# A change to a kernel

A Trainium2 kernel in raw Bass. Each change is traced through the code before it is run; then its result is given, and at the end why.

## The inputs

From the reference program:

~~~python
kernel_name = 'mk_perceiver_d1_seqx_r2_258c3a'
~~~

The reference program's inputs, by name, type and shape:

~~~text
x: float32 [16, 64, 512]
ctx_1024: float32 [16, 1601, 512]
mask_BxSxS2_ik1: int32 [16, 64, 1601]
L0_xattn_gamma: float32 [512]
L0_xattn_beta: float32 [512]
L0_attn_W_qkv: float32 [1536, 512]
L0_attn_W_out: float32 [512, 512]
L0_ffn_router_w: float32 [8, 512]
L0_ffn_expert_w1: float32 [8, 2048, 512]
L0_ffn_expert_w2: float32 [8, 512, 2048]
~~~

## The kernel

This version passes the check below. Parts that the changes do not touch are left out, as marked.

~~~python
from contextlib import ExitStack
import concourse.bass as bass
from concourse import mybir
ALU = mybir.AluOpType
ACT = mybir.ActivationFunctionType
AX = mybir.AxisListType
F32 = mybir.dt.float32
F32R = mybir.dt.float32r
I32 = mybir.dt.int32
P = 128
BATCH, SEQ, D = 16, 64, 512
T = 1601
TILES = BATCH * SEQ // P
KC = D // P
BLK = 512
CHUNKS = -(-T // P)
T_REST = T - (CHUNKS - 1) * P
NBLK = -(-T // BLK)
EXPERTS, FFN = 8, 2048
FB = FFN // BLK
FC = FFN // P
WB, WBLK = 2 * FB, KC * BLK
# ... lines 23 to 25 left out
ROOM = TOKENS // P + 1
PLACES = EXPERTS * ROOM
ROW = 16
WIDTHS = (288, 320, 288, 272, 256, 248, 240, 240)
MORE = 15
WIDEST = max(WIDTHS)
KINDS = WIDTHS + (P,)
LAG = 2
RING = 4
UP_BANKS = 3
TURN = 7
# ... lines 37 to 43 left out
C_ID, C_TRI, C_ONE, C_ME, C_SPARE, C_EXP = 0, P, 2 * P, 3 * P, 3 * P + 1, 3 * P + 2
# ... lines 45 to 50 left out
RESTS = 3
LAST = TILES - 1
def fill_order():
# ... lines 54 to 56 left out
    for kind in ("xq", "rest0", "rest1", "qr"):
# ... lines 58 to 61 left out
    for kind in ("xq", "rest0", "rest1"):
        yield kind, 1, 0
    for r in range(1, TILES):
        for n in range(NBLK):
            yield "p", r - 1, n
        for kind, t in (("logit", r - 3), ("xn", r - 2), ("qr", r), ("rank", r - 3), ("g", r - 2), ("s", r - 2),
                        ("u", r - 2), ("pt", r - 2), ("out", r - 2), ("xq", r + 1), ("rest0", r + 1),
                        ("rest1", r + 1), ("xr", r - 2)):
            if 0 <= t < TILES:
# ... lines 71 to 80 stand in the diff
def by_act(kind, t, n):
    if kind == "xn":
# ... lines 83 to 85 left out
def filled_at(kind, t, n=0):
    return FILL[kind, t, n] + 1
def copied_at(kind, t, n=0):
    i = FILL[kind, t, n]
    return ACTS[i], ACTS[:i + 1].count(ACTS[i])
def bank_at(kind, t, n=0):
    return NBLK + FILL[kind, t, n] % BANKS
def bank_before(kind, t, n=0):
    i = FILL[kind, t, n]
    return copied_at(*FILLS[i - BANKS]) if i >= BANKS else None
def scored_at(j, blk):
    return j * (NBLK - 1) + blk + 1
def summed_at(j, blk):
    return j * NBLK + PV_ORDER.index(blk) + 1
class Steps:
    def __init__(self, engine, semaphore):
        self.engine, self.semaphore, self.before, self.n = engine, semaphore, 0, 0
# ... lines 103 to 106 left out
    def enter(self, turn, per_turn):
        self.start = self.before + self.n
        self.before, self.n, self.per_turn = turn * per_turn + self.start, 0, per_turn
    def leave(self, turns):
        assert self.n == self.per_turn, self.n
        self.before, self.n = self.start + turns * self.per_turn, 0
def tiles_in(width):
# ... lines 114 to 119 stand in the diff
PER_TURNED_TILE = [len(tiles_in(width)) * int(width > 2 * P) for width in KINDS]
class Window:
    def __init__(self, kind, turn=None):
# ... lines 123 to 129 stand in the diff
STATIC = [Window(kind) for kind in range(EXPERTS)]
def block_due(w, c):
    if c % 2:
        return None
    if c < 8:
        return w, 4 + c // 2
# ... lines 136 to 141 stand in the diff
    same = [v for v in STATIC[:w.kind] if not v.turned and (w.turned or v.par == w.par)]
    return same[-1].at(PER_TILE, len(same[-1].tiles)) if same else 0
def build(nc, x, ctx_in, ctx_turned, mask, gamma, beta, w_qkv, w_out, w_router, w1, w2, consts, acc):
    tokens_x = nc.dram_tensor("tokens_x", (TOKENS + P, D), F32, kind="Internal").ap()
    slots_m = nc.dram_tensor("slots_m", (PLACES * P, ROW), F32, kind="Internal").ap()
    with ExitStack() as stack:
        def sb(name, shape, dt=F32):
            return stack.enter_context(nc.sbuf_tensor(name, shape, dt))
        def sem(name):
            return stack.enter_context(nc.semaphore(name))
        res = sb("res", [P, TILES * D])
        cst = sb("cst", [P, C_END])
        small = sb("small", [P, 64])
        route = sb("route", [P, 1400])
        zeros = sb("zeros", [P, D])
# ... lines 157 to 164 stand in the diff
        yT = sb("yT", [P, KC, WIDEST])
# ... lines 166 to 174 stand in the diff
        hid = sb("hid", [P, 2, WIDEST])
        sb("arena_end", [P, 392])
        def view(at, *dims):
            n = 1
            for d in dims:
                n *= d
            a = arena[:, at:at + n]
            if len(dims) == 2:
                a = a.rearrange("p (a b) -> p a b", a=dims[0])
            if len(dims) == 3:
                a = a.rearrange("p (a b c) -> p a b c", a=dims[0], b=dims[1])
            return a
        ident = cst[:, C_ID:C_ID + P]
# ... lines 188 to 197 left out
        xn = arena[:, 4096:4608]
        xnT = view(4608, KC, P)
        gT = view(5120, KC, P)
        uu = arena[:, 5632:6144]
        xr = [arena[:, 6144 + i * D:6144 + (i + 1) * D] for i in range(2)]
        xrT = view(7168, KC, P)
# ... lines 204 to 206 left out
        mask_sb = arena[:, 8192:8192 + T].bitcast(I32)
        bound = arena[:, 9793:9793 + T]
        prob = arena[:, 11394:11394 + T]
# ... lines 210 to 215 stand in the diff
        probT = view(37888, CHUNKS, P)
        xqT = view(39552, KC, P)
        xq = arena[:, 40064:40064 + D]
# ... lines 219 to 222 left out
        rest = [view(42632 + i * 2 * D, 2, D) for i in range(RESTS)]
        yb = [yb_space[:, i * D:(i + 1) * D] for i in range(2)]
        xg = [rows_space[:, t, :] for t in range(3)]
        xT_parts = [[xT[:, par, part, :].rearrange("p (k t) -> p k t", k=KC) for part in range(2)] for par in range(2)]
# ... lines 227 to 231 left out
        var, half = small[:, 9:10], small[:, 18:19]
# ... lines 233 to 236 left out
        at = [0]
        def rt(*dims):
            n = dims[0] * (dims[1] if len(dims) == 2 else 1)
            a = route[:, at[0]:at[0] + n]
            at[0] += n
            return a.rearrange("p (a b) -> p a b", a=dims[0]) if len(dims) == 2 else a
        logit, logit2, tmp, rank = rt(EXPERTS), rt(EXPERTS), rt(EXPERTS), rt(EXPERTS)
# ... lines 244 to 247 left out
        cum = [rt(EXPERTS) for _ in range(TILES + 1)]
        best, low, posf, token = rt(TOP_K), rt(1), rt(TOP_K), rt(1)
        ratio = [rt(1) for _ in range(2)]
# ... lines 251 to 257 stand in the diff
        order_f, count_p, over, lots, base = (rt(EXPERTS) for _ in range(5))
        step_order, step_base, ends = rt(EXPERTS), rt(EXPERTS), rt(EXPERTS + 1)
        over_i, lots_i = rt(EXPERTS).bitcast(I32), rt(EXPERTS).bitcast(I32)
# ... lines 261 to 264 left out
        more_e, more_at = rt(MORE).bitcast(I32), rt(MORE).bitcast(I32)
        assert at[0] <= 1400
        ps = stack.enter_context(nc.psum_tensor("ps", [P, 8 * BLK], F32))
        def bank(i, n=1):
            return ps[:, i * BLK:(i + n) * BLK]
# ... lines 270 to 275 stand in the diff
        v_own, p_own = sem("v_own"), sem("p_own")
        xq_ready = sem("xq_ready")
        filled = sem("filled")
        copied = {True: sem("copied_by_act"), False: sem("copied_by_dve")}
        scored = sem("scored")
# ... lines 281 to 284 left out
        pv_block = sem("pv_block")
# ... lines 286 to 300 left out
        order_ready, more_ready = sem("order_ready"), sem("more_ready")
        row_steps = sem("row_steps")
        m_here = sem("m_here")
        x_here = [sem(f"x_here{t}") for t in range(3)]
        raw_here = [sem(f"raw_here{j}") for j in range(WB)]
        w_high_ready, w_ready = sem("w_high_ready"), sem("w_ready")
        x_turned, x_high_ready, x_ready = sem("x_turned"), sem("x_high_ready"), sem("x_ready")
        up_done, gelu_done = sem("up_done"), sem("gelu_done")
        h_high_ready, h_ready = sem("h_high_ready"), sem("h_ready")
# ... lines 310 to 316 stand in the diff
        def load_block(eng, e, j):
            w, n = (w2, j // 2) if j % 2 else (w1, j // 2)
            eng.dma_start(w_raw[j], w[bass.ds(e, 1), :, n * WBLK:(n + 1) * WBLK].rearrange("o p n -> p (o n)")
                          ).then_inc(raw_here[j], 16)
        def wait_past(eng, semaphore, value):
            if not isinstance(value, int) or value > 0:
                eng.wait_ge(semaphore, value)
        def tile_of(j):
            return res[:, j * D:(j + 1) * D]
        def runs(j):
            return 0 <= j < TILES
        def carry_waits(dve):
            dve.memset(small[:, 20:21], 0.0)
        def carry_pool_waits(pool, own, column=22):
# ... lines 331 to 335 left out
        def wait_copied(eng, kind, t, n=0):
            act, count = copied_at(kind, t, n)
            eng.wait_ge(copied[act], count)
# ... lines 339 to 350 stand in the diff
                for b in range(2):
                    sp.dma_start(rest[p % RESTS][0:T_REST, b, :], ctx_in[2 * p + b, (CHUNKS - 1) * P:T, :]
                                 ).then_inc(rest_here[p % RESTS], 16)
            def load_turned(p, blk):
                if p >= 1:
                    sp.wait_ge(scored, scored_at(p - 1, blk))
# ... lines 357 to 363 left out
            def store_sum(t):
                act, count = copied_at("out", t)
                sp.wait_ge(copied[act], count)
                sp.dma_start(acc[t * P:(t + 1) * P, :], tile_of(t)).then_inc(acc_set, 16)
            def store_token(t):
                sp.wait_ge(xn2_ready, t + 1)
                sp.dma_start(tokens_x[t * P:(t + 1) * P, :], xr[t % 2]).then_inc(x_out[t % 2], 16)
            sp.dma_start(res[:, 0:D], x[0:P, :]).then_inc(x_in, 16)
            sp.dma_start(raw_q, w_qkv[:, 0:WBLK].rearrange("p (k h) -> p k h", k=KC)).then_inc(wq_in, 16)
            sp.dma_start(raw_k, w_qkv[:, WBLK:2 * WBLK].rearrange("p (k h) -> p k h", k=KC)).then_inc(wk_in, 16)
# ... lines 374 to 380 left out
            sp.dma_start(raw_v, w_qkv[:, 2 * WBLK:].rearrange("p (k h) -> p k h", k=KC)).then_inc(wv_in, 16)
# ... lines 382 to 385 left out
            sp.dma_start(slots_m.rearrange("(p s) d -> p s d", p=P), nobody).then_inc(zero_out, 16)
            sp.dma_start(tokens_x[TOKENS:TOKENS + P, :], zeros[:]).then_inc(zero_out, 16)
            sp.dma_start(acc[TOKENS:TOKENS + P, :], zeros[:]).then_inc(acc_set, 16)
# ... lines 389 to 397 left out
            for r in range(1, TILES):
                if runs(r + 1):
# ... lines 400 to 419 stand in the diff
                store_token(t)
            sp.wait_ge(acc_set, 16 * (TILES + 1))
            for par in range(2):
                sp.wait_ge(x_out[par], 16 * (TILES // 2))
            sp.wait_ge(order_ready, 1)
            for w in STATIC[1:]:
                e = sp.value_load(order_i[0:1, w.kind:w.kind + 1], min_val=0, max_val=EXPERTS - 1)
                before = STATIC[w.kind - 1]
                for f in range(FB):
                    sp.wait_ge(up_done, before.at(PER_CHUNK, 4 * f + 4))
                    load_block(sp, e, 2 * f)
                    sp.wait_ge(down_done, before.at(PER_CHUNK, 4 * f + 4))
# ... lines 432 to 445 stand in the diff
            def bounds(p):
                pool.wait_ge(mask_in, p * 16 + 16)
# ... lines 448 to 450 left out
                pool.tensor_scalar(bound, mask_sb, 0, MASKED - LIMIT, ALU.is_equal, ALU.mult).then_inc(bound_ready, 1)
            def add_bias(j):
                pool.wait_ge(xq_ready, j + 1)
                carry_pool_waits(pool, own)
                pool.tensor_tensor(tile_of(j), tile_of(j), bet, ALU.add).then_inc(biased, 1)
# ... lines 456 to 460 left out
            def send(t):
                par = t % 2
# ... lines 463 to 470 left out
            pool.iota(row_no, pattern=[[1, PLACES]], base=0, channel_multiplier=PLACES).then_inc(row_counted, 1)
# ... lines 472 to 485 left out
            for t in range(LAST - 2, TILES):
                send(t)
# ... lines 488 to 511 stand in the diff
            pool.wait_ge(order_ready, 1)
            for w in STATIC[1:]:
                fetch(w, pool.value_load(row_i[0:1, w.kind:w.kind + 1], min_val=0, max_val=(EXPERTS - 1) * ROOM * P))
                if w.kind == 2:
# ... lines 516 to 534 stand in the diff
            def open_fill(kind, t, n=0):
                if (prev := bank_before(kind, t, n)) is not None:
# ... lines 537 to 539 left out
            def turn_weights(kind, raw, hc):
                o = open_fill(kind, 0, hc)
                for k in range(KC):
                    mm = pe.transpose(o[:, k * P:(k + 1) * P], raw[:, k, hc * P:(hc + 1) * P], ident)
                mm.then_inc(filled, 1)
            def fold(kind, left, right):
                for m in range(KC):
                    o = open_fill(kind, 0, m)
                    for hc in range(KC):
                        mm = pe.matmul(o, left[:, hc, m * P:(m + 1) * P], right[:, hc, :],
                                       start=(hc == 0), stop=(hc == KC - 1))
                    mm.then_inc(filled, 1)
            def turn_rows(kind, t, rows):
                o = open_fill(kind, t)
                for k in range(KC):
                    mm = pe.transpose(o[:, k * P:(k + 1) * P], rows[:, k * P:(k + 1) * P], ident)
                mm.then_inc(filled, 1)
# ... lines 557 to 559 left out
            def turn_rest(p):
                pe.wait_ge(rest_here[p % RESTS], p // RESTS * 32 + 32)
                for b in range(2):
# ... lines 563 to 566 left out
                    mm.then_inc(filled, 1)
            def scores(p, blk):
# ... lines 569 to 573 left out
                for k in range(KC):
                    for b in range(2):
                        mm = pe.matmul(bank(blk)[64 * b:64 * b + 64, :], xqT[:, k, 64 * b:64 * b + 64],
                                       ctxT[blk][:, b, k, :], start=(k == 0), stop=(k == KC - 1))
                mm.then_inc(scored, 1)
            def rest_scores(p):
                wait_copied(pe, "rest1", p)
                o = open_fill("qr", p)
                for k in range(KC):
                    for b in range(2):
                        mm = pe.matmul(o[64 * b:64 * b + 64, 0:T_REST], xqT[:, k, 64 * b:64 * b + 64],
                                       ctxT_rest[:, b, k, :], start=(k == 0), stop=(k == KC - 1))
                mm.then_inc(filled, 1)
            def turn_prob(j):
                pe.wait_ge(exp_done, j + 1)
                for n, blk in enumerate(PV_ORDER):
                    o = open_fill("p", j, n)
                    for c in range(4 * blk, min(4 * blk + 4, CHUNKS)):
                        m = P if c < CHUNKS - 1 else T_REST
                        rows = prob_by_row[:, blk, c % 4, :] if blk < NBLK - 1 else prob[:, c * P:T]
                        mm = pe.transpose(o[0:m, (c % 4) * P:(c % 4 + 1) * P], rows, ident)
                    mm.then_inc(filled, 1)
            def sums(j, blk):
                n = PV_ORDER.index(blk)
# ... lines 598 to 604 stand in the diff
                chunks = range(4 * blk, min(4 * blk + 4, CHUNKS))
# ... lines 606 to 612 stand in the diff
                mm.then_inc(pv_block, 1)
            def turn_first(t):
                pe.wait_ge(xn_ready, t + 1)
                turn_rows("xn", t, xn)
            def keys(t):
                wait_copied(pe, "xn", t)
                o = open_fill("g", t)
                for hc in range(KC):
                    for k in range(KC):
                        mm = pe.matmul(o[:, hc * P:(hc + 1) * P], scores_w[:, k, hc * P:(hc + 1) * P], xnT[:, k, :],
                                       start=(k == 0), stop=(k == KC - 1))
                mm.then_inc(filled, 1)
            def own_scores(t):
                wait_copied(pe, "g", t)
                o = open_fill("s", t)
                for k in range(KC):
                    mm = pe.matmul(o[:, 0:P], gT[:, k, :], xnT[:, k, :], start=(k == 0), stop=(k == KC - 1))
                mm.then_inc(filled, 1)
            def values(t):
                wait_copied(pe, "xn", t)
                o = open_fill("u", t)
                for k in range(KC):
                    mm = pe.matmul(o, xnT[:, k, :], values_w[:, k, :], start=(k == 0), stop=(k == KC - 1))
                mm.then_inc(filled, 1)
            def turn_own_probs(t):
                wait_copied(pe, "s", t)
                o = open_fill("pt", t)
                pe.transpose(o[:, 0:P], pr, ident).then_inc(filled, 1)
            def weigh(t):
                wait_copied(pe, "pt", t)
                wait_copied(pe, "u", t)
                o = open_fill("out", t)
                pe.matmul(o, prT, uu, start=True, stop=True).then_inc(filled, 1)
            def turn_second(t):
                pe.wait_ge(xn2_ready, t + 1)
                turn_rows("xr", t, xr[t % 2])
            def router(t):
                wait_copied(pe, "xr", t)
                if t == 0:
                    pe.wait_ge(rw_in, 16)
                o = open_fill("logit", t)
                for k in range(KC):
                    mm = pe.matmul(o[:, 0:EXPERTS], xrT[:, k, :], rw_sb[:, k, :], start=(k == 0), stop=(k == KC - 1))
                mm.then_inc(filled, 1)
            def ranks(t):
                par = t % 2
                pe.wait_ge(picked, t + 1)
                o = open_fill("rank", t)[:, 0:EXPERTS]
                pe.matmul(o, before_me, both[par], start=True, stop=False)
                pe.matmul(o, ones, cum[t], start=False, stop=True).then_inc(filled, 1)
# ... lines 663 to 722 left out
            turn_first(LAST - 1)
            sums(LAST, PV_ORDER[2])
# ... lines 725 to 745 stand in the diff
            pe.matmul(bank(6)[:, 0:EXPERTS], ones, cum[TILES], start=True, stop=True).then_inc(count_done, 1)
# ... lines 747 to 755 stand in the diff
                if t == 0:
                    pe.wait_ge(yT_by_act, w.at(PER_TURNED, 2))
                    pe.wait_ge(yT_by_dve, w.at(PER_TURNED, 2))
                else:
                    pe.wait_ge(y_ready, w.at(PER_TILE, t))
                for d in range(KC):
                    mm = pe.transpose(bank(TURN)[0:m, d * P:(d + 1) * P], yT[:, d, a:a + m], ident)
                mm.then_inc(y_turned, 1)
            def up(w, c):
# ... lines 765 to 767 left out
                if c == 0:
                    pe.wait_ge(x_ready, w.at(PER_TILE, len(w.tiles)))
                if c >= UP_BANKS:
                    pe.wait_ge(gelu_done, w.at(PER_CHUNK, c - UP_BANKS + 1))
                else:
                    wait_past(pe, gelu_done, w.at(PER_CHUNK, 0))
# ... lines 774 to 780 left out
                mm.then_inc(up_done, 1)
            def down(w, c):
                f, q = divmod(c, 4)
                pe.wait_ge(h_ready, w.at(PER_CHUNK, c + 1))
# ... lines 785 to 800 left out
                else:
                    cols = slice(q * BLK, (q + 1) * BLK)
                    for t, (a, m) in enumerate(w.tiles):
# ... lines 804 to 806 left out
                        mm = pe.matmul(o, h_low[:, a:a + m], high[:, cols], start=False, stop=final)
                mm.then_inc(down_done, 1)
            for t in range(len(STATIC[0].tiles)):
                turn_x(STATIC[0], t)
            for w in STATIC:
                last = STATIC[w.kind - 1] if w.kind else None
                then = STATIC[w.kind + 1] if w.kind + 1 < EXPERTS else None
                for c in range(FC):
# ... lines 815 to 819 left out
                    if c in (3, 5, 7) and last and last.turned and (c - 3) // 2 < len(last.tiles):
                        turn_y(last, (c - 3) // 2)
                    if c in (9, 11, 13) and then and (c - 9) // 2 < len(then.tiles):
# ... lines 823 to 842 stand in the diff
                act.wait_ge(filled, filled_at(kind, t, n))
                o = bank(bank_at(kind, t, n))
                act.copy(dst, shown(o) if shown else o).then_inc(copied[True], 1)
            def by_chunk(o):
                return o.rearrange("p (k t) -> p k t", k=KC)
            def copy_query(p):
                act.wait_ge(filled, filled_at("xq", p))
                act.mul(xqT, by_chunk(bank(bank_at("xq", p))), SCALE).then_inc(copied[True], 1)
# ... lines 851 to 863 left out
            def own_exps(t):
                act.wait_ge(top_ready, t + 1)
                if t == 0:
                    act.wait_ge(pr_clear, 1)
                else:
                    act.wait_ge(filled, filled_at("pt", t - 1))
                o = bank(bank_at("s", t))
                for b in range(2):
                    q = slice(64 * b, 64 * b + 64)
                    e = nc.scalar.activation(pr[q, 64 * b:64 * b + 64], o[q, 64 * b:64 * b + 64], ACT.Exp,
                                             bias=own_negtop[q, :], scale=SCALE, accum_out=own_sum[q, :])
                e.then_inc(copied[True], 1)
            def gate_exp(t):
                act.wait_ge(picked, t + 1)
                nc.scalar.activation(ratio[t % 2], ratio[t % 2], ACT.Exp).then_inc(ratio_ready, 1)
            def split_high(w, j):
                act.wait_ge(raw_here[j], w.at([1] * len(KINDS), 1) * 16)
                act.copy(w_high[j], w_raw[j]).then_inc(w_high_ready, 1)
# ... lines 882 to 899 left out
            for r in range(1, TILES):
# ... lines 901 to 913 left out
                if runs(r - 2):
                    copy_fill("xr", r - 2, xrT, shown=by_chunk)
            copy_probs(LAST)
            copy_fill("xn", LAST - 1, xnT, shown=by_chunk)
# ... lines 918 to 935 stand in the diff
                wait_past(act, h_ready, w.at(PER_CHUNK, c - 1))
                nc.scalar.activation(hid[:, c % 2, 0:w.width], bank(c % UP_BANKS)[:, 0:w.width], ACT.Gelu).then_inc(gelu_done, 1)
            def high_h(w, c):
                act.wait_ge(gelu_done, w.at(PER_CHUNK, c + 1))
                wait_past(act, down_done, w.at(PER_CHUNK, c - RING + 1))
                act.copy(h_ring[:, c % RING, 0, 0:w.width], hid[:, c % 2, 0:w.width]).then_inc(h_high_ready, 1)
# ... lines 942 to 948 stand in the diff
                wait_past(act, y_turned, w.at(PER_TURNED_TILE))
                for d in range(2):
                    act.copy(yT[:, d, 0:w.width], bank(UP_BANKS + d)[:, 0:w.width]).then_inc(yT_by_act, 1)
# ... lines 952 to 954 left out
            for w in STATIC:
                last = STATIC[w.kind - 1] if w.kind else None
                then = STATIC[w.kind + 1] if w.kind + 1 < EXPERTS else None
                for c in range(FC):
# ... lines 959 to 962 left out
                    if (due := block_due(w.kind, c)):
# ... lines 964 to 980 stand in the diff
            def rsqrt_start(v, variance):
                own.then_next(dve.tensor_scalar(v, variance, EPS, None, ALU.add))
# ... lines 983 to 1000 left out
            def copy_fill(kind, n, dst):
                dve.wait_ge(filled, filled_at(kind, 0, n))
                dve.tensor_copy(dst, bank(bank_at(kind, 0, n))).then_inc(copied[False], 1)
# ... lines 1004 to 1046 left out
            def tops(t):
                dve.wait_ge(filled, filled_at("s", t))
                o = bank(bank_at("s", t))
                for b in range(2):
                    q = slice(64 * b, 64 * b + 64)
                    own.then_next(dve.tensor_reduce(own_top[q, :], o[q, 64 * b:64 * b + 64], AX.X, ALU.max))
                dve.tensor_scalar(own_negtop, own_top, -SCALE, None, ALU.mult).then_inc(top_ready, 1)
            def copy_pt(t):
                wait_copied(dve, "s", t)
                own.then_next(dve.reciprocal(own_inv, own_sum))
                dve.wait_ge(filled, filled_at("pt", t))
                dve.tensor_copy(prT, bank(bank_at("pt", t))[:, 0:P]).then_inc(copied[False], 1)
            def second_norm(t):
                dve.wait_ge(filled, filled_at("out", t))
                dve.scalar_tensor_tensor(out=tile_of(t), in0=bank(bank_at("out", t)), scalar=own_inv,
                                         in1=tile_of(t), op0=ALU.mult, op1=ALU.add).then_inc(copied[False], 1)
                wait_copied(dve, "out", t)
                if t >= 2:
                    dve.wait_ge(filled, filled_at("xr", t - 2))
                    dve.wait_ge(x_out[t % 2], t // 2 * 16)
                normalize(xr[t % 2], tile_of(t)).then_inc(xn2_ready, 1)
# ... lines 1068 to 1070 left out
                dve.tensor_copy(logit, bank(bank_at("logit", t))[:, 0:EXPERTS]).then_inc(copied[False], 1)
# ... lines 1072 to 1090 left out
                dve.tensor_tensor(rank, bank(bank_at("rank", t))[:, 0:EXPERTS], room_row, ALU.add).then_inc(copied[False], 1)
# ... lines 1092 to 1103 left out
            def split_low(w, j):
                dve.wait_ge(w_high_ready, w.at(PER_BLOCK, j + 1))
                dve.tensor_tensor(w_low[j], w_raw[j], w_high[j].bitcast(F32), ALU.subtract).then_inc(w_ready, 1)
# ... lines 1107 to 1127 left out
            for r in range(1, TILES):
# ... lines 1129 to 1135 left out
                if runs(r - 2):
                    tops(r - 2)
                    copy_pt(r - 2)
                    second_norm(r - 2)
# ... lines 1140 to 1159 stand in the diff
            own.then_next(dve.scalar_tensor_tensor(out=key, in0=count, scalar=float(EXPERTS), in1=expert_key,
                                                   op0=ALU.mult, op1=ALU.subtract))
# ... lines 1162 to 1172 left out
            dve.tensor_scalar(row_i, order_f, float(ROOM * P), None, ALU.mult).then_inc(order_ready, 1)
            def count_more():
# ... lines 1175 to 1202 left out
                dve.tensor_scalar(more_at, more_f, base[:, 0:1], float((PLACES - 1) * P), ALU.add, ALU.min
                                  ).then_inc(more_ready, 1)
            def low_h(w, c):
                dve.wait_ge(h_high_ready, w.at(PER_CHUNK, c + 1))
                dve.tensor_tensor(h_ring[:, c % RING, 1, 0:w.width], hid[:, c % 2, 0:w.width],
                                  h_ring[:, c % RING, 0, 0:w.width].bitcast(F32), ALU.subtract).then_inc(h_ready, 1)
# ... lines 1209 to 1215 stand in the diff
                wait_past(dve, y_turned, w.at(PER_TURNED_TILE))
                for d in range(2, KC):
                    dve.tensor_copy(yT[:, d, 0:w.width], bank(UP_BANKS + d)[:, 0:w.width]).then_inc(yT_by_dve, 1)
            def gate(w, t):
                a, m = w.tiles[t]
                if w.turned:
                    dve.wait_ge(y_turned, w.at(PER_TURNED_TILE, t + 1))
                    y = bank(TURN)[0:m, :]
# ... lines 1224 to 1236 stand in the diff
            for w in STATIC:
                last = STATIC[w.kind - 1] if w.kind else None
                then = STATIC[w.kind + 1] if w.kind + 1 < EXPERTS else None
                for c in range(FC):
# ... lines 1241 to 1249 left out
                    if c in (3, 5, 7) and last and last.turned and (c - 3) // 2 < len(last.tiles):
                        gate(last, (c - 3) // 2)
                    if c in (9, 11, 13) and then and (c - 9) // 2 < len(then.tiles):
# ... lines 1253 to 1271 stand in the diff
    import concourse.bacc as bacc
    from concourse.bass_utils import run_bass_kernel_spmd
# ... lines 1274 to 1305 left out
~~~

## The check

Each version is built for the chip and then run in the instruction-level simulator with its race detector on. The run must end, and the outputs must be finite and agree with the reference within bounds. A version can fail by a data race, a semaphore race, a deadlock, NaN or inf, wrong values, a read of memory that it has not written, or a refusal by the build. The simulator fills memory that was never written with NaN and refuses most reads of bytes that still belong to an earlier tile.

## Change 1, to the kernel above

~~~diff
--- before.py
+++ after.py
@@ -71,10 +71,10 @@
                 yield kind, t, 0
     for n in range(NBLK):
         yield "p", LAST, n
-    for kind, t in (("logit", LAST - 2), ("xn", LAST - 1), ("rank", LAST - 2), ("g", LAST - 1), ("u", LAST - 1),
-                    ("s", LAST - 1), ("xn", LAST), ("g", LAST), ("pt", LAST - 1), ("s", LAST), ("out", LAST - 1),
-                    ("u", LAST), ("pt", LAST), ("xr", LAST - 1), ("out", LAST), ("logit", LAST - 1), ("xr", LAST),
-                    ("logit", LAST), ("rank", LAST - 1), ("rank", LAST)):
+    for kind, t in (("logit", LAST - 2), ("xn", LAST - 1), ("rank", LAST - 2), ("g", LAST - 1), ("s", LAST - 1),
+                    ("u", LAST - 1), ("pt", LAST - 1), ("xn", LAST), ("out", LAST - 1), ("g", LAST), ("s", LAST),
+                    ("u", LAST), ("xr", LAST - 1), ("pt", LAST), ("logit", LAST - 1), ("out", LAST),
+                    ("rank", LAST - 1), ("xr", LAST), ("logit", LAST), ("rank", LAST)):
         yield kind, t, 0
 FILLS = list(fill_order())
 FILL = {key: i for i, key in enumerate(FILLS)}
@@ -114,6 +114,7 @@
     return [(a, min(P, width - a)) for a in range(0, width, P)]
 PER_CHUNK = [FC] * len(KINDS)
 PER_BLOCK = [WB] * len(KINDS)
+PER_WINDOW = [1] * len(KINDS)
 PER_TILE = [len(tiles_in(width)) for width in KINDS]
 PER_THIRD = [[int(len(tiles_in(width)) > t) for width in KINDS] for t in range(3)]
 PER_TURNED = [2 * int(width > 2 * P) for width in KINDS]
@@ -123,7 +124,7 @@
         self.kind, self.turn, self.width = kind, turn, KINDS[kind]
         self.tiles = tiles_in(self.width)
         self.turned = self.width > 2 * P
-        self.par, self.ring = kind % 2, kind % 3
+        self.par, self.ring = kind % 2, kind % 4
     def at(self, per_window, k=0):
         base = sum(per_window[:self.kind]) + k
         return base if self.turn is None else self.turn * per_window[self.kind] + base
@@ -136,6 +137,13 @@
     return (w + 1, c // 2 - 4) if w + 1 < EXPERTS else None
 def yb_of(w, t):
     return (w.at(PER_TILE, t)) % 2 if w.turn is None else 0
+def adds_before(w, half):
+    if w.turn is None:
+        return (w.at(PER_TILE) + 1 - half) // 2
+    return STATIC_ADDS[half] + (w.turn if half == 0 else 0)
+STATIC_ADDS = [(sum(PER_TILE[:EXPERTS]) + 1 - half) // 2 for half in range(2)]
+def turn_bank(w, t):
+    return TURN if w.kind or t == 0 else UP_BANKS + t - 1
 def y_bank(w, t):
     return UP_BANKS + 2 * w.par + t
 def y_free(w):
@@ -157,8 +165,8 @@
         row_no = sb("row_no", [P, PLACES], I32)[:]
         with nc.sbuf_tensor("arena", [P, 45704], F32) as arena:
             pass
-        with (nc.sbuf_tensor("before_b", [P, 13312], F32), nc.sbuf_tensor("w_raw_b", [P, 2, WBLK], F32) as w_raw_b,
-              nc.sbuf_tensor("before_a", [P, 8192], F32), nc.sbuf_tensor("w_raw_a", [P, 6, WBLK], F32) as w_raw_a):
+        with (nc.sbuf_tensor("before_raw", [P, 13312], F32), nc.sbuf_tensor("w_raw_a", [P, 6, WBLK], F32) as w_raw_a,
+              nc.sbuf_tensor("w_raw_b", [P, 2, WBLK], F32) as w_raw_b):
             pass
         high_c = sb("high_c", [P, 2, WBLK], F32R)
         h_ring = sb("h_ring", [P, RING, 2, WIDEST], F32R)
@@ -166,9 +174,9 @@
         sb("gap", [P, 256])
         high_a = sb("high_a", [P, 2, WBLK], F32R)
         yb_space = sb("yb_space", [P, 2 * D])
+        low_a = sb("low_a", [P, 6, WBLK], F32R)
         low_b = sb("low_b", [P, 2, WBLK], F32R)
         high_b = sb("high_b", [P, 4, WBLK], F32R)
-        low_a = sb("low_a", [P, 6, WBLK], F32R)
         rows_space = sb("rows_space", [P, 3, D])
         sb("rows_end", [P, 128])
         xT = sb("xT", [P, 2, 2, KC * WIDEST], F32R)
@@ -210,6 +218,7 @@
         prob_by_row = prob[:, 0:T - T_REST].rearrange("q (b p c) -> q b c p", p=P, c=BLK // P)
         ctxb = [view(13312 + i * 4096, 2, 4, D) for i in range(NBLK - 1)]
         ctxT = [view(25600 + i * 4096, 2, KC, BLK) for i in range(NBLK - 1)]
+        ctxb_last = [view(25600 + i * 4096, 2, 4, D) for i in range(NBLK - 1)]
         raw_q, raw_k = [view(17408 + i * WBLK, KC, D) for i in range(2)]
         turned_q, turned_k = [view(21504 + i * WBLK, KC, D) for i in range(2)]
         raw_v, raw_out, turned_v = raw_q, raw_k, turned_q
@@ -251,7 +260,7 @@
         pos = [rt(TOP_K).bitcast(I32) for _ in range(2)]
         meta = [rt(TOP_K, ROW) for _ in range(2)]
         meta_i = [m.bitcast(I32) for m in meta]
-        ahead = [[rt(ROW) for _ in range(3)] for _ in range(3)]
+        ahead = [rt(3, ROW) for _ in range(4)]
         room_row, capacity = rt(EXPERTS), rt(EXPERTS)
         count, key, place = rt(EXPERTS), rt(EXPERTS), rt(EXPERTS)
         pairs, pairs2 = rt(EXPERTS, EXPERTS), rt(EXPERTS, EXPERTS)
@@ -270,6 +279,7 @@
         x_in, x1_in, x_rest_in, cst_in, gb_in = sem("x_in"), sem("x1_in"), sem("x_rest_in"), sem("cst_in"), sem("gb_in")
         wq_in, wk_in, wv_in, wo_in, rw_in = sem("wq_in"), sem("wk_in"), sem("wv_in"), sem("wo_in"), sem("rw_in")
         ctx_here = [sem(f"ctx_here{b}") for b in range(NBLK - 1)]
+        ctx_last_here = [sem(f"ctx_last_here{b}") for b in range(NBLK - 1)]
         ctxT_here = [sem(f"ctxT_here{b}") for b in range(NBLK - 1)]
         rest_here = [sem(f"rest_here{i}") for i in range(RESTS)]
         mask_in = sem("mask_in")
@@ -310,7 +320,7 @@
         down_done = sem("down_done")
         yT_by_act, yT_by_dve = sem("yT_by_act"), sem("yT_by_dve")
         y_turned, y_ready = sem("y_turned"), sem("y_ready")
-        added = sem("added")
+        added = [sem(f"added{half}") for half in range(2)]
         block = stack.enter_context(nc.Block())
         def in_use(eng):
             return eng.value_load(used[0:1, :], min_val=0, max_val=MORE)
@@ -339,12 +349,14 @@
         @block.sync
         def _(sp):
             def load_ctx(p, blk):
-                if p >= 1:
+                if p == LAST:
+                    sp.wait_ge(scored, scored_at(LAST, blk))
+                elif p >= 1:
                     sp.wait_ge(pv_block, summed_at(p - 1, blk))
                 for b in range(2):
-                    sp.dma_start(ctxb[blk][:, b, :, :],
+                    sp.dma_start((ctxb_last if p == LAST else ctxb)[blk][:, b, :, :],
                                  ctx_in[2 * p + b, blk * BLK:(blk + 1) * BLK, :].rearrange("(p c) d -> p c d", p=P)
-                                 ).then_inc(ctx_here[blk], 16)
+                                 ).then_inc((ctx_last_here if p == LAST else ctx_here)[blk], 16)
             def load_rest(p):
                 if p >= RESTS:
                     sp.wait_ge(pv_block, summed_at(p - RESTS, NBLK - 1))
@@ -400,20 +412,22 @@
                     for blk in range(NBLK - 1):
                         load_turned(r + 1, blk)
                 for blk in range(NBLK - 1):
-                    if r == LAST:
-                        sp.wait_ge(scored, scored_at(LAST, blk))
-                        load_block(sp, 0, 2 * blk)
-                        load_block(sp, 0, 2 * blk + 1)
-                    if blk == NBLK - 2 and runs(r - 2):
+                    if r < LAST and blk == NBLK - 2 and runs(r - 2):
                         store_sum(r - 2)
                     load_ctx(r, blk)
                     if blk == 0 and runs(r + 2):
                         load_mask(r + 2)
                         load_rest(r + 2)
+                if r == LAST:
+                    for blk in range(NBLK - 1):
+                        sp.wait_ge(pv_block, summed_at(LAST - 1, blk))
+                        load_block(sp, 0, 2 * blk)
+                        load_block(sp, 0, 2 * blk + 1)
+                    store_sum(r - 2)
                 if runs(r - 2):
                     store_token(r - 2)
+            sp.wait_ge(pv_block, summed_at(LAST, 0))
             for j in range(6, WB):
-                sp.wait_ge(pv_block, summed_at(LAST, 0))
                 load_block(sp, 0, j)
             for t in (LAST - 1, LAST):
                 store_sum(t)
@@ -432,14 +446,15 @@
                     load_block(sp, e, 2 * f + 1)
             sp.wait_ge(more_ready, 1)
             more = in_use(sp)
-            with sp.Fori(0, MORE) as i:
-                with sp.If(more > i):
-                    w = Window(EXPERTS, i)
-                    e = sp.value_load(more_e[0:1, bass.ds(i, 1)], min_val=0, max_val=EXPERTS - 1)
-                    sp.wait_ge(up_done, w.at(PER_CHUNK))
-                    sp.wait_ge(down_done, w.at(PER_CHUNK))
-                    for j in range(WB):
-                        load_block(sp, e, j)
+            with sp.If(more > 0):
+                with sp.Fori(0, MORE) as i:
+                    with sp.If(more > i):
+                        w = Window(EXPERTS, i)
+                        e = sp.value_load(more_e[0:1, bass.ds(i, 1)], min_val=0, max_val=EXPERTS - 1)
+                        sp.wait_ge(up_done, w.at(PER_CHUNK))
+                        sp.wait_ge(down_done, w.at(PER_CHUNK))
+                        for j in range(WB):
+                            load_block(sp, e, j)
         @block.gpsimd
         def _(pool):
             own = Steps(pool, p_own)
@@ -488,24 +503,27 @@
             places_kept(TILES)
             rows = Steps(pool, row_steps)
             def fetch(w, row):
-                for t, (a, m) in enumerate(w.tiles):
-                    pool.dma_start(ahead[w.ring][t][0:m, :], slots_m[bass.ds(row + a, m), :]).then_inc(m_here, 16)
+                n = len(w.tiles)
+                pool.dma_start(ahead[w.ring][:, 0:n, :], slots_m[bass.ds(row, n * P), :].rearrange("(t p) d -> p t d", p=P)
+                               ).then_inc(m_here, 16)
                 wait_past(pool, x_turned, w.at(PER_TILE))
-                pool.wait_ge(m_here, w.at(PER_TILE, len(w.tiles)) * 16)
+                pool.wait_ge(m_here, w.at(PER_WINDOW, 1) * 16)
                 for t, (a, m) in enumerate(w.tiles):
                     carry_pool_waits(pool, rows, 27)
                     pool.indirect_dma_start(
                         out=xg[t][0:m, :], out_offset=None, in_=tokens_x,
-                        in_offset=bass.IndirectOffsetOnAxis(ap=ahead[w.ring][t].bitcast(I32)[0:m, 1:2], axis=0)
+                        in_offset=bass.IndirectOffsetOnAxis(ap=ahead[w.ring][:, t, :].bitcast(I32)[0:m, 1:2], axis=0)
                     ).then_inc(x_here[t], 16)
             def add(w):
+                for half in range(2):
+                    wait_past(pool, added[half], adds_before(w, half) * 16)
                 for t, (a, m) in enumerate(w.tiles):
                     pool.wait_ge(y_ready, w.at(PER_TILE, t + 1))
                     carry_pool_waits(pool, own)
                     pool.indirect_dma_start(
-                        out=acc, out_offset=bass.IndirectOffsetOnAxis(ap=ahead[w.ring][t].bitcast(I32)[0:m, 1:2], axis=0),
-                        in_=yb[yb_of(w, t)][0:m, :], in_offset=None, compute_op=ALU.add).then_inc(added, 16)
-                    pool.wait_ge(added, w.at(PER_TILE, t + 1) * 16)
+                        out=acc, out_offset=bass.IndirectOffsetOnAxis(ap=ahead[w.ring][:, t, :].bitcast(I32)[0:m, 1:2],
+                                                                      axis=0),
+                        in_=yb[yb_of(w, t)][0:m, :], in_offset=None, compute_op=ALU.add).then_inc(added[yb_of(w, t)], 16)
             for par in range(2):
                 pool.wait_ge(x_out[par], 16 * (TILES // 2))
             fetch(STATIC[0], 0)
@@ -516,19 +534,23 @@
                     pool.wait_ge(acc_set, 16 * (TILES + 1))
                 if w.kind >= 2:
                     add(STATIC[w.kind - 2])
+            pool.wait_ge(more_ready, 1)
+            more = in_use(pool)
             add(STATIC[-2])
             add(STATIC[-1])
-            pool.wait_ge(more_ready, 1)
-            more = in_use(pool)
-            with pool.Fori(0, MORE) as i:
-                own.enter(i, 1)
-                rows.enter(i, 1)
-                with pool.If(more > i):
-                    w = Window(EXPERTS, i)
-                    fetch(w, pool.value_load(more_at[0:1, bass.ds(i, 1)], min_val=0, max_val=(PLACES - 1) * P))
-                    add(w)
-                own.leave(MORE)
-                rows.leave(MORE)
+            with pool.If(more > 0):
+                with pool.Fori(0, MORE) as i:
+                    own.enter(i, 1)
+                    rows.enter(i, 1)
+                    with pool.If(more > i):
+                        w = Window(EXPERTS, i)
+                        fetch(w, pool.value_load(more_at[0:1, bass.ds(i, 1)], min_val=0, max_val=(PLACES - 1) * P))
+                        add(w)
+                        pool.wait_ge(added[0], (adds_before(w, 0) + 1) * 16)
+                    own.leave(MORE)
+                    rows.leave(MORE)
+            for half in range(2):
+                pool.wait_ge(added[half], STATIC_ADDS[half] * 16)
         @block.tensor
         def _(pe):
             att_ps = bank(NBLK - 1)
@@ -598,7 +620,9 @@
                 if n == 0 and j >= 1:
                     pe.wait_ge(att_read, j)
                 wait_copied(pe, "p", j, n)
-                if blk < NBLK - 1:
+                if blk < NBLK - 1 and j == LAST:
+                    pe.wait_ge(ctx_last_here[blk], 32)
+                elif blk < NBLK - 1:
                     pe.wait_ge(ctx_here[blk], j * 32 + 32)
                 else:
                     pe.wait_ge(rest_here[j % RESTS], j // RESTS * 32 + 32)
@@ -606,7 +630,8 @@
                 for c in chunks:
                     m = P if c < CHUNKS - 1 else T_REST
                     for b in range(2):
-                        rows = ctxb[blk][:, b, c % 4, :] if blk < NBLK - 1 else rest[j % RESTS][0:T_REST, b, :]
+                        here = ctxb_last if j == LAST else ctxb
+                        rows = here[blk][:, b, c % 4, :] if blk < NBLK - 1 else rest[j % RESTS][0:T_REST, b, :]
                         mm = pe.matmul(att_ps[64 * b:64 * b + 64, :], probT[0:m, c, 64 * b:64 * b + 64], rows,
                                        start=(n == 0 and c == chunks[0]),
                                        stop=(n == NBLK - 1 and c == chunks[-1]))
@@ -725,21 +750,21 @@
             ranks(LAST - 2)
             sums(LAST, PV_ORDER[3])
             keys(LAST - 1)
+            own_scores(LAST - 1)
             values(LAST - 1)
-            own_scores(LAST - 1)
+            turn_own_probs(LAST - 1)
             turn_first(LAST)
+            weigh(LAST - 1)
             keys(LAST)
-            turn_own_probs(LAST - 1)
             own_scores(LAST)
-            weigh(LAST - 1)
             values(LAST)
+            turn_second(LAST - 1)
             turn_own_probs(LAST)
-            turn_second(LAST - 1)
+            router(LAST - 1)
             weigh(LAST)
-            router(LAST - 1)
+            ranks(LAST - 1)
             turn_second(LAST)
             router(LAST)
-            ranks(LAST - 1)
             ranks(LAST)
             for kind, t, n in FILLS[-BANKS:]:
                 wait_copied(pe, kind, t, n)
@@ -747,9 +772,11 @@
             def turn_x(w, t):
                 a, m = w.tiles[t]
                 pe.wait_ge(x_here[t], w.at(PER_THIRD[t], 1) * 16)
-                wait_past(pe, x_ready, w.at(PER_TILE, t))
+                if w.kind:
+                    pe.wait_ge(x_ready, w.at(PER_TILE, t))
+                o = bank(turn_bank(w, t))
                 for k in range(KC):
-                    mm = pe.transpose(bank(TURN)[:, k * P:k * P + m], xg[t][0:m, k * P:(k + 1) * P], ident[0:m, 0:m])
+                    mm = pe.transpose(o[:, k * P:k * P + m], xg[t][0:m, k * P:(k + 1) * P], ident[0:m, 0:m])
                 mm.then_inc(x_turned, 1)
             def turn_y(w, t):
                 a, m = w.tiles[t]
@@ -823,20 +850,22 @@
                         if c == 9 and last and last.turned:
                             pe.wait_ge(y_ready, last.at(PER_TILE, len(last.tiles)))
                         turn_x(then, (c - 9) // 2)
+                if w.kind == 1:
+                    pe.wait_ge(more_ready, 1)
+                    more = in_use(pe)
             for c in range(FC - LAG, FC):
                 down(STATIC[-1], c)
-            pe.wait_ge(more_ready, 1)
-            more = in_use(pe)
-            with pe.Fori(0, MORE) as i:
-                with pe.If(more > i):
-                    w = Window(EXPERTS, i)
-                    turn_x(w, 0)
-                    for c in range(FC):
-                        up(w, c)
-                        if c >= LAG:
-                            down(w, c - LAG)
-                    for c in range(FC - LAG, FC):
-                        down(w, c)
+            with pe.If(more > 0):
+                with pe.Fori(0, MORE) as i:
+                    with pe.If(more > i):
+                        w = Window(EXPERTS, i)
+                        turn_x(w, 0)
+                        for c in range(FC):
+                            up(w, c)
+                            if c >= LAG:
+                                down(w, c - LAG)
+                        for c in range(FC - LAG, FC):
+                            down(w, c)
         @block.scalar
         def _(act):
             def copy_fill(kind, t, dst, n=0, shown=None):
@@ -918,18 +947,18 @@
             gate_exp(LAST - 2)
             for j in range(2):
                 split_high(STATIC[0], j)
+            copy_fill("g", LAST - 1, gT, shown=by_chunk)
+            own_exps(LAST - 1)
+            copy_fill("u", LAST - 1, uu)
             act.wait_ge(pv_block, NBLK * TILES)
-            split_high(STATIC[0], 2)
-            copy_fill("g", LAST - 1, gT, shown=by_chunk)
-            copy_fill("u", LAST - 1, uu)
-            own_exps(LAST - 1)
             copy_fill("g", LAST, gT, shown=by_chunk)
             own_exps(LAST)
             copy_fill("u", LAST, uu)
             copy_fill("xr", LAST - 1, xrT, shown=by_chunk)
+            split_high(STATIC[0], 2)
+            gate_exp(LAST - 1)
+            copy_fill("xr", LAST, xrT, shown=by_chunk)
             split_high(STATIC[0], 3)
-            copy_fill("xr", LAST, xrT, shown=by_chunk)
-            gate_exp(LAST - 1)
             gate_exp(LAST)
             def gelu(w, c):
                 act.wait_ge(up_done, w.at(PER_CHUNK, c + 1))
@@ -942,7 +971,7 @@
             def high_x(w, t):
                 a, m = w.tiles[t]
                 act.wait_ge(x_turned, w.at(PER_TILE, t + 1))
-                act.copy(xT_parts[w.par][0][:, :, a:a + m], bank(TURN).rearrange("p (k t) -> p k t", k=KC)[:, :, 0:m]
+                act.copy(xT_parts[w.par][0][:, :, a:a + m], bank(turn_bank(w, t)).rearrange("p (k t) -> p k t", k=KC)[:, :, 0:m]
                          ).then_inc(x_high_ready, 1)
             def keep_y(w):
                 act.wait_ge(down_done, w.at(PER_CHUNK, FC))
@@ -964,17 +993,19 @@
                         split_high(STATIC[due[0]], due[1])
                     if c in (9, 11, 13) and then and (c - 9) // 2 < len(then.tiles):
                         high_x(then, (c - 9) // 2)
-            act.wait_ge(more_ready, 1)
-            more = in_use(act)
-            with act.Fori(0, MORE) as i:
-                with act.If(more > i):
-                    w = Window(EXPERTS, i)
-                    for j in range(WB):
-                        split_high(w, j)
-                    high_x(w, 0)
-                    for c in range(FC):
-                        gelu(w, c)
-                        high_h(w, c)
+                if w.kind == 1:
+                    act.wait_ge(more_ready, 1)
+                    more = in_use(act)
+            with act.If(more > 0):
+                with act.Fori(0, MORE) as i:
+                    with act.If(more > i):
+                        w = Window(EXPERTS, i)
+                        for j in range(WB):
+                            split_high(w, j)
+                        high_x(w, 0)
+                        for c in range(FC):
+                            gelu(w, c)
+                            high_h(w, c)
         @block.vector
         def _(dve):
             own = Steps(dve, v_own)
@@ -1140,20 +1171,22 @@
                 attended(r - 1)
                 first_norm(r - 1)
             route_first(LAST - 2)
+            for j in range(2):
+                split_low(STATIC[0], j)
             route_second(LAST - 2)
             attended(LAST)
+            tops(LAST - 1)
             first_norm(LAST)
-            tops(LAST - 1)
+            copy_pt(LAST - 1)
             dve.wait_ge(filled, filled_at("xn", LAST))
             dve.tensor_copy(xnT, bank(bank_at("xn", LAST)).rearrange("p (k t) -> p k t", k=KC)).then_inc(copied[False], 1)
-            copy_pt(LAST - 1)
+            second_norm(LAST - 1)
             tops(LAST)
-            second_norm(LAST - 1)
             copy_pt(LAST)
+            route_first(LAST - 1)
             second_norm(LAST)
-            route_first(LAST - 1)
+            route_second(LAST - 1)
             route_first(LAST)
-            route_second(LAST - 1)
             route_second(LAST)
             dve.wait_ge(count_done, 1)
             own.then_next(dve.tensor_copy(count, bank(6)[:, 0:EXPERTS]))
@@ -1209,7 +1242,7 @@
             def low_x(w, t):
                 a, m = w.tiles[t]
                 dve.wait_ge(x_high_ready, w.at(PER_TILE, t + 1))
-                dve.tensor_tensor(xT_parts[w.par][1][:, :, a:a + m], bank(TURN).rearrange("p (k t) -> p k t", k=KC)[:, :, 0:m],
+                dve.tensor_tensor(xT_parts[w.par][1][:, :, a:a + m], bank(turn_bank(w, t)).rearrange("p (k t) -> p k t", k=KC)[:, :, 0:m],
                                   xT_parts[w.par][0][:, :, a:a + m].bitcast(F32), ALU.subtract).then_inc(x_ready, 1)
             def keep_y(w):
                 dve.wait_ge(down_done, w.at(PER_CHUNK, FC))
@@ -1224,13 +1257,13 @@
                 else:
                     dve.wait_ge(down_done, w.at(PER_CHUNK, FC))
                     y = bank(y_bank(w, t))[0:m, :]
-                dve.wait_ge(m_here, w.at(PER_TILE, len(w.tiles)) * 16)
+                dve.wait_ge(m_here, w.at(PER_WINDOW, 1) * 16)
                 if w.turn is None:
-                    wait_past(dve, added, (w.at(PER_TILE, t) - 1) * 16)
+                    wait_past(dve, added[yb_of(w, t)], w.at(PER_TILE, t) // 2 * 16)
                 else:
-                    dve.wait_ge(added, w.at(PER_TILE) * 16)
-                dve.tensor_scalar(yb[yb_of(w, t)][0:m, :], y, ahead[w.ring][t][0:m, 0:1], None, ALU.mult).then_inc(y_ready, 1)
-            for j in range(4):
+                    dve.wait_ge(added[0], adds_before(w, 0) * 16)
+                dve.tensor_scalar(yb[yb_of(w, t)][0:m, :], y, ahead[w.ring][0:m, t, 0:1], None, ALU.mult).then_inc(y_ready, 1)
+            for j in range(2, 4):
                 split_low(STATIC[0], j)
             for t in range(len(STATIC[0].tiles)):
                 low_x(STATIC[0], t)
@@ -1253,19 +1286,21 @@
                         low_x(then, (c - 9) // 2)
                 if w.kind == 0:
                     count_more()
+                if w.kind == 1:
+                    dve.wait_ge(more_ready, 1)
+                    more = in_use(dve)
             for t in range(len(STATIC[-1].tiles)):
                 gate(STATIC[-1], t)
-            dve.wait_ge(more_ready, 1)
-            more = in_use(dve)
-            with dve.Fori(0, MORE) as i:
-                with dve.If(more > i):
-                    w = Window(EXPERTS, i)
-                    for j in range(WB):
-                        split_low(w, j)
-                    low_x(w, 0)
-                    for c in range(FC):
-                        low_h(w, c)
-                    gate(w, 0)
+            with dve.If(more > 0):
+                with dve.Fori(0, MORE) as i:
+                    with dve.If(more > i):
+                        w = Window(EXPERTS, i)
+                        for j in range(WB):
+                            split_low(w, j)
+                        low_x(w, 0)
+                        for c in range(FC):
+                            low_h(w, c)
+                        gate(w, 0)
 def kernel(x, ctx_1024, mask_BxSxS2_ik1, L0_xattn_gamma, L0_xattn_beta, L0_attn_W_qkv, L0_attn_W_out,
            L0_ffn_router_w, L0_ffn_expert_w1, L0_ffn_expert_w2):
     import numpy as np
~~~

### Trace

1. Hunks in order.
- `fill_order`: new order of the last PSUM fills.
- `PER_WINDOW`; `ring` becomes `kind % 4`; new `adds_before`, `STATIC_ADDS`, `turn_bank`.
- SBUF: `w_raw_a`/`w_raw_b` and `low_a`/`low_b`/`high_b` swap places; new views `ctxb_last`; `ahead` becomes four `[P,3,ROW]` tables.
- Semaphores: `ctx_last_here`, and `added` split in two.
- SP: last context goes to `ctxb_last`, expert 0 blocks load after `pv_block`, `store_sum(5)` comes later, loops sit under `If(more > 0)`.
- Pool: one metadata DMA per window, `add` waits at its start, final waits.
- PE: `sums` reads `ctxb_last`, tail reordered, `turn_x` uses `turn_bank`.
- ACT and DVE: tails reordered, `split_low` 0 and 1 earlier, new `added`/`m_here` counts, `more` read earlier.

2. Fill order against PE (LAST=7). Listed: logit5, xn6, rank5, g6, s6, u6, pt6, xn7, out6, g7, s7, u7, xr6, pt7, logit6, out7, rank6, xr7, logit7, rank7. The PE tail from `keys(LAST - 1)` issues g6, s6, u6, pt6, xn7, out6, g7, s7, u7, xr6, pt7, logit6, out7, rank6, xr7, logit7, rank7. Equal.

3. Does each copying engine increment in that order? ACT: xn6, g6, s6, u6, g7, s7, u7, xr6, xr7, as in the list. DVE: logit5, rank5, pt6, xn7, out6, pt7, logit6, out7, rank6, logit7, rank7, also as in the list. `copied_at` counts hold.

4. Is there a wait cycle in the tails? `NBLK`=4; banks 4 to 7 suggest BANKS=4, though its line is left out. pt7 needs s7 copied, hence `tops(7)`, which follows `second_norm(6)`, which needs out6, filled earlier. logit6 needs xr6 copied; ACT reaches it after u7. rank6 needs `route_first(6)`, which precedes `second_norm(7)`. xr7 needs `second_norm(7)`. ACT's `gate_exp(6)` needs only picked=7, so the xr7 copy follows. `route_first(7)` then gets logit7. No cycle.

5. Can `split_low` 0 or 1 on DVE block? It needs ACT's `split_high` 0 and 1, behind `gate_exp(5)`, satisfied by `route_first(5)`, which is already issued. They need `raw_here[0..1]`: SP waits scored(7, blk) and `pv_block` for tile 6, all PE work before `turn_first(6)`. SP's `store_sum(5)` comes after the loads. It closes.

6. Scratch in the tails. g7 overwrites `gT` after filled(g7), past s6. `uu` is rewritten after filled(u7), past out6. `prT` after filled(pt7), past out6. `xnT` after filled(xn7), past u6. `xrT` for tile 7 after filled(xr7), past logit6. `own_negtop` for tile 7 after filled(s7); pt6 already waited for s6 copied by ACT. `own_sum` for tile 7 waits for `tops(7)`, after `copy_pt(6)`. Each has a printed wait.

7. Arena layout in fp32 words. `high_c` 4096, `h_ring` 4·2·320=2560, `yT` 1280, `gap` 256, `high_a` 4096 and `yb_space` 1024 end at 13312. Then `low_a` 13312–25600, `low_b` 25600–29696, `high_b` 29696–37888. `w_raw_a` spans 13312–25600 and `w_raw_b` 25600–29696, so the in-place subtraction still pairs raw with low. `rows_space` stays at 37888.

8. Do loads hit live context? Blocks 2b and 2b+1 cover `ctxb[b]` (13312+4096b), last read by `sums(6,b)`; `sp.wait_ge(pv_block, summed_at(LAST - 1, blk))` closes it. `ctxb_last[b]` covers `ctxT[b]`; scored(7,b) closes it. Blocks 6 and 7 cover `ctxb_last[0]`, behind `summed_at(LAST, 0)`. `high_b` covers `ctxb_last[1..2]`. Which j map to it is left out; if `high_a` holds j=0,1, `split_high` 2 comes after `act.wait_ge(pv_block, NBLK * TILES)`. Words 8192–12288 under `high_a` overlap `prob`, but ACT's earlier xn6 copy follows PE's transposes of it.

9. Context semaphores: tiles 0 to 6 use `ctx_here` up to 224; tile 7 uses `ctx_last_here` 32, from two DMAs of 16. The full count is needed, so an intermediate mix cannot pass.

10. `turn_bank`: window 0 has tiles in banks 7, 3, 4. Bank 3 was read by `attended(7)`, before xn_ready 8, which PE has waited for. Banks 4 and 7 are released by the `FILLS[-BANKS:]` waits. The down product of window 0 enters banks 3 to 6 only after `up` waited x_ready=3, so both readers are done. Later windows keep bank 7 with an x_ready wait. PE, ACT and DVE touch different banks meanwhile.

11. Metadata fetch. Window 0: n=3, rows 0–383, layout `(t p)`, identical slots to before. Static maximum row 7·1152 plus 384 stays under 9216; extra windows read 128 rows. `m_here` target for kind 0 is 16, kind 7 is 128, turn i is (9+i)·16; Pool waits each before the next.

12. Ring reuse: `fetch(w)` overwrites the table of w−4. `add(w-3)`, one iteration earlier, waited for all adds before it, w−4 included. Kind 8 takes ring 0, last used by kind 4, covered by `add(6)`. Later turns wait at the end of each body. It holds.

13. Counts of `added`. Tiles 3,3,3,3,2,2,2,2 make 20, so `STATIC_ADDS`=[10,10]. Tile N waits N//2 on its half: N=0→0, N=5→2 (tiles 1,3), N=19→9. The next add on a half needs that gate's `y_ready`, so one increment source per half is in flight. Turn 0 waits 160 on both.

14. Two adds of one window can now overlap in `acc`. The Trainium skill's DMA page warns that an accumulate beside another on the same bytes can lose an addition. Tokens within one expert's window are distinct, and windows are still serialized by the start waits. Only filler slots may share a spare row: if expert 0 has under 256 tokens, tiles 1 and 2 can both name one. Filler values and indices sit in left-out lines; the spare rows come after the tokens. A checker that is strict about them, or treats `acc` as one range, would report it. That stays a residual risk.

15. `route` grows by 192−144=48 words under `assert at[0] <= 1400`; the total cannot be formed. `more` is read after `more_ready`, produced by `count_more` in window 0, while PE and ACT wait at the end of window 1: no cycle.

16. Weighing: orders, banks, overlays and counts agree. The riskiest access is the overlapping accumulate into `acc`; across windows the start waits of `add` close it, and within a window distinct tokens do. A pass is forecast, with a data race at that place as the main alternative.

Verdict before the run: it passes the check (chance of passing: 73 in 100).

### Result

The version passed the check. It also gave the right result on a Trainium2 chip.

## Why change 1 passed

A near version failed with a data race:

~~~text
RaceCondition: Single-core race (core 0)
WRITE(route) without proper synchronization with prior op READ(route) that updates added1 to 16, but this WRITE only waited on added1 >= 0. The current op is SDMA packets on SWDGE queue 0 (qPoolDynamic) engines 0,1,2,3,4,5,6,7,8,9,10,11,12,13,14,15 (#31 on engine 0).
Prior Instruction I-902 :  PL DMACopy out=[dt.float32@out_0_set:[[512, 1152], [1, 512]]] in=[dt.float32@yb_space_set+512:[[1024, 128], [1, 512]], dt.int32@route_set+261:[[1400, 128], [1, 1]], R[Pool_last_index_900]] queue=qPoolDynamic mode=Copy oob_is_err=True cce_op=AluOpType.add single_packet=False ant_dge_precooked=False  update:S[added1]+=16
[cut]
~~~

From that version to this one:

~~~diff
--- before.py
+++ after.py
@@ -125,5 +125,5 @@
         self.tiles = tiles_in(self.width)
         self.turned = self.width > 2 * P
-        self.par, self.ring = kind % 2, kind % 3
+        self.par, self.ring = kind % 2, kind % 4
     def at(self, per_window, k=0):
         base = sum(per_window[:self.kind]) + k
@@ -261,5 +261,5 @@
         meta = [rt(TOP_K, ROW) for _ in range(2)]
         meta_i = [m.bitcast(I32) for m in meta]
-        ahead = [rt(3, ROW) for _ in range(3)]
+        ahead = [rt(3, ROW) for _ in range(4)]
         room_row, capacity = rt(EXPERTS), rt(EXPERTS)
         count, key, place = rt(EXPERTS), rt(EXPERTS), rt(EXPERTS)
~~~

The change removes `pool.wait_ge(added, w.at(PER_TILE, t + 1) * 16)` after each add, so `add(w)` can now return with indirect DMAs still reading their index columns from `ahead`.

The near version kept three tables. Pool runs `add(STATIC[0])` in the iteration of kind 2, then `fetch` of kind 3 writes table 0 again. `add(STATIC[0])` itself waits for no count of `added`, because `adds_before` is 0 on both halves. The message fits this: the prior DMA reads `yb_space_set+512` (half 1), is the first to bring `added1` to 16, and takes its index from `route`, while the writer had only `added1 >= 0`. The likely pair is tile 1 of window 0 against the metadata DMA of kind 3.

With `kind % 4` and four tables, table 0 is next written by kind 4. One iteration earlier `add(STATIC[1])` ran `wait_past(pool, added[half], adds_before(w, half) * 16)`: three earlier tiles give 2 and 1, so 32 on half 0 and 16 on half 1. All three index reads are then over. Turns of the loop end with `pool.wait_ge(added[0], (adds_before(w, 0) + 1) * 16)`.

The deciding rule comes from the message and is supported by the skill's DMA page: a rewrite of an index table needs the completion count of the indirect DMA reading it.

The trace in hindsight. The forecast was right. Step 12 decided it: it pairs `fetch(w)` with the table of w−4 and finds the wait in `add(w-3)`, exactly what three tables lack. Step 13's counts (10 per half, 160 for turn 0) recount correctly. Step 16 ranks the overlapping accumulate as riskiest, though the near version broke at the table rewrite. Step 14's doubt about filler slots rested on left-out lines; the pass settles that the checker reports nothing there for these inputs. Step 4 and the bank 4 release in step 10 rest on BANKS=4, whose line is left out; step 8 rests partly on the unseen map of j to `high_a` and `high_b`. Step 15 could not total `route`; the build's acceptance settles it.

To carry over. When a per-DMA completion wait is moved to the start of the next group, find which later write reuses the index table those DMAs read, and count whether the ring is deep enough for a moved wait to come before that write.
